# A change to a kernel

A Trainium2 kernel in raw Bass. Each change is traced through the code before it is run; then its result is given, and at the end why.

## The inputs

From the reference program:

~~~python
kernel_name = 'mk_metaformer_d2_conv_nchw128_0a6681'
~~~

The reference program's inputs, by name, type and shape:

~~~text
x: float32 [2, 128, 64, 64]
L0_conv_b1_offw: float32 [2, 128, 1, 1]
L0_conv_b1_offb: float32 [2]
L0_conv_b1_modw: float32 [1, 128, 1, 1]
L0_conv_b1_modb: float32 [1]
L0_conv_b1_regw: float32 [256, 128, 1, 1]
L0_conv_b1_gng: float32 [256]
L0_conv_b1_gnb: float32 [256]
L0_conv_b2_offw: float32 [2, 128, 1, 1]
L0_conv_b2_offb: float32 [2]
L0_conv_b2_modw: float32 [1, 128, 1, 1]
L0_conv_b2_modb: float32 [1]
L0_conv_b2_regw: float32 [256, 128, 1, 1]
L0_conv_b2_gng: float32 [256]
L0_conv_b2_gnb: float32 [256]
L0_conv_b3_offw: float32 [18, 128, 3, 3]
L0_conv_b3_offb: float32 [18]
L0_conv_b3_modw: float32 [9, 128, 3, 3]
L0_conv_b3_modb: float32 [9]
L0_conv_b3_regw: float32 [256, 128, 3, 3]
L0_conv_b3_gng: float32 [256]
L0_conv_b3_gnb: float32 [256]
L0_conv_b4_offw: float32 [98, 128, 7, 7]
L0_conv_b4_offb: float32 [98]
L0_conv_b4_modw: float32 [49, 128, 7, 7]
L0_conv_b4_modb: float32 [49]
L0_conv_b4_regw: float32 [256, 128, 7, 7]
L0_conv_b4_gng: float32 [256]
L0_conv_b4_gnb: float32 [256]
L0_conv_pool_w: float32 [256, 128, 1, 1]
L0_conv_pool_gng: float32 [256]
L0_conv_pool_gnb: float32 [256]
L0_conv_fuse_w: float32 [128, 1280, 1, 1]
L0_conv_fuse_gng: float32 [128]
L0_conv_fuse_gnb: float32 [128]
L0_ffn_router_w: float32 [128, 8]
L0_ffn_router_b: float32 [8]
L0_ffn_expert_w: float32 [8, 128, 128]
L0_ffn_expert_b: float32 [8, 128]
L1_conv_in_proj_w: float32 [512, 128]
L1_conv_dwconv_w: float32 [512, 1, 5, 5]
L1_conv_conv1d_w: float32 [256, 1, 4]
L1_conv_conv1d_b: float32 [256]
L1_conv_x_proj_w: float32 [40, 256]
L1_conv_dt_proj_w: float32 [256, 8]
L1_conv_dt_proj_b: float32 [256]
L1_conv_A_log: float32 [256, 16]
L1_conv_D: float32 [256]
L1_conv_out_proj_w: float32 [128, 256]
L1_conv_ca_fc1_w: float32 [16, 256]
L1_conv_ca_fc2_w: float32 [256, 16]
L1_conv_sa_conv_w: float32 [1, 2, 7]
L1_ffn_gate_w: float32 [64, 128]
L1_ffn_gate_b: float32 [64]
L1_ffn_weight1: float32 [64, 129, 512]
L1_ffn_weight2: float32 [64, 513, 128]
~~~

## The kernel

This version passes the check below. Parts that the changes do not touch are left out, as marked.

~~~python
from contextlib import ExitStack
import numpy as np
import concourse.bass as bass
from concourse import mybir
ALU = mybir.AluOpType
ACT = mybir.ActivationFunctionType
F32 = mybir.dt.float32
I32 = mybir.dt.int32
AX_X = mybir.AxisListType.X
P = 128
B = 2
H = W = 64
# ... lines 13 to 17 left out
GROUPS = TILES // TPG
# ... lines 19 to 22 left out
BRANCHES = [("b4", 7), ("b3", 3), ("b1", 1), ("b2", 1)]
TAPS_OF = [k * k for _, k in BRANCHES]
TAPS = sum(TAPS_OF)
FIRST_TAP = [sum(TAPS_OF[:i]) for i in range(len(BRANCHES))]
# ... lines 27 to 70 left out
def table_writer(sp, tables, t):
# ... lines 72 to 84 left out
    def image(b, part, index):
        count = TILES // B // TABLE_PARTS
        r, v, h = index // 4, index // 2 % 2, index % 2
# ... lines 88 to 103 left out
    for tap in work[part * share:(part + 1) * share]:
# ... lines 105 to 149 left out
def image_norm(nc, ident, d, tables, t, fu):
# ... lines 151 to 155 left out
    with ExitStack() as ctx:
# ... lines 157 to 178 left out
        def _(sp):
# ... lines 180 to 193 left out
            for part in range(TABLE_PARTS):
                sp.wait_ge(normed, (part + 1) * (GPB // TABLE_PARTS))
                for index in range(8):
                    image(0, part, index)
# ... lines 198 to 227 left out
        def _(dve):
# ... lines 229 to 231 left out
            for g in range(GROUPS):
# ... lines 233 to 240 left out
                dve.sem_inc(moments, 1)
# ... lines 242 to 249 left out
                dve.sem_inc(normed, 1)
# ... lines 251 to 295 left out
SLOTS_IN = len(BRANCHES) + 1
COLS_GN = SLOTS_IN * HALVES
TERMS = len(BRANCHES) * HALVES
# ... lines 299 to 317 left out
def deformable(nc, d, ident, tables, t, fu, xp_dram, y_dram, stats_sb, mean_sb):
# ... lines 319 to 337 left out
    LAST_TAP = [t0 + taps - 1 for t0, taps in zip(FIRST_TAP, TAPS_OF)]
    VT = TPG // 2
    AT = TPG - VT
    LAG = 2
    BEHIND = 1
    ROWS = SPAN // W
    with ExitStack() as ctx:
# ... lines 345 to 351 left out
        index_sb = sb("index", [P, 2, TAPS, TPG], I32)
# ... lines 353 to 404 left out
        acc_free = sem("acc_free")
        y_counted = sem("y_counted")
        y_free = sem("y_free")
        stored = [sem(f"stored{br}") for br in range(len(BRANCHES))]
# ... lines 409 to 419 left out
        def group_loop(eng, unit, after=lambda g, ring, tap: None):
# ... lines 421 to 435 left out
        def _(sp):
            _, image = table_writer(sp, tables, t)
            def load_strip(b, gl):
                row = slice(gl * ROWS, gl * ROWS + STRIP_ROWS) if isinstance(gl, int) else bass.ds(gl * ROWS, STRIP_ROWS)
                sp.dma_start(strip[:], xp_dram[:, b, row, :]).then_inc(strip_loaded, 16)
            def load_tap(g, tap, pair):
                sp.wait_ge(multiplied, g * TAPS + tap + 3)
                at = slice(tap, tap + 1) if isinstance(tap, int) else bass.ds(tap, 1)
                sp.dma_start(tapw[pair][:].unsqueeze(1), d["tap_w"][:, at, :]).then_inc(tap_loaded[pair], 16)
            def store(b, gl, br):
                at = slice(gl * SPAN, (gl + 1) * SPAN) if isinstance(gl, int) else bass.ds(gl * SPAN, SPAN)
                sp.wait_ge(acc_free, (b * GPB + gl) * len(BRANCHES) + br + 4)
                for h in range(HALVES):
                    sp.dma_start(y_dram[br][b, h, :, at], y_sb[br][:, h, :]).then_inc(stored[br], 16)
            def settle(b, gl, br):
                sp.wait_ge(stored[br], (b * GPB + gl + 1) * (16 * HALVES))
                sp.sem_inc(y_free, 1)
# ... lines 453 to 460 left out
            def serve(b, gl, nb, ngl):
                g = b * GPB + gl
                first = LAG if g > 0 else LAG + 6 * SLOTS
                for tap in range(LAG, first):
                    load_tap(g, tap, tap % 2)
                    at = tap - LAG - 2
# ... lines 467 to 478 left out
                for rounds in (LOOPS[LAG] if g > 0 else 0, LOOPS[LAG + SLOTS * LOOPS[LAG]]) if g < LOOPED else ():
# ... lines 480 to 485 left out
                for tap in range(tap, TAPS):
                    load_tap(g, tap, tap % 2)
                    hidden(g, tap)
                    if tap == LAST_TAP[0] + 5:
# ... lines 490 to 492 left out
                for tap in range(LAG):
                    load_tap(g + 1, tap, tap % 2)
                    hidden(g + 1, tap)
                for br in range(1, len(BRANCHES)):
                    store(b, gl, br)
                for br in range(1, len(BRANCHES)):
                    settle(b, gl, br)
            for tap in range(LAG):
# ... lines 501 to 505 left out
            sp.sem_inc(y_free, 2 * len(BRANCHES))
# ... lines 507 to 511 left out
        def _(pool):
            def unit(g, ring, use, tap, slot, pair):
                n = g * TAPS + tap
                if g == GPB and isinstance(tap, int) and tap == 0:
# ... lines 516 to 518 left out
                pool.sem_inc(fetch, 1)
# ... lines 520 to 526 left out
        def _(dve):
# ... lines 528 to 533 left out
            def unit(g, ring, use, tap, slot, pair):
                n = g * TAPS + tap
                if isinstance(tap, int) and tap == 0:
# ... lines 537 to 540 left out
                if not isinstance(tap, int) or tap + 2 < TAPS:
                    deal(ring, tap + 2, (slot + 2) % SLOTS)
                elif g + 1 < GROUPS:
# ... lines 544 to 547 left out
                if not isinstance(tap, int) or tap + SLOTS < TAPS:
                    list_rows(ring, tap + SLOTS, slot)
                elif g + 1 < GROUPS:
# ... lines 551 to 562 left out
                nc.vector.tensor_tensor(sampled[pair][:], left, part_ps[:, :, 1, :], ALU.add).then_inc(summed, 1)
# ... lines 564 to 571 left out
            def count(g, br):
                done = g * len(BRANCHES) + br
                dve.wait_ge(acc_free, done + 4)
                for h in range(HALVES):
                    nc.vector.bn_stats(stats_sb[:, br, h, bass.ds((g + 1) * 6, 6)],
                                       y_sb[br][:, h, :]).then_inc(y_counted, 1)
# ... lines 578 to 612 left out
            def factors(c):
# ... lines 614 to 625 left out
                dve.sem_inc(raw_free, 1)
            def weights(c, ring):
# ... lines 628 to 634 left out
                dve.sem_inc(weight_ready, 1)
# ... lines 636 to 653 left out
            def hidden(at):
                v = nc.vector
                f, k = fusing(at, 8)
                if at == 1:
                    dve.wait_ge(y_counted, 1 + 2 * HALVES * (len(BRANCHES) - 1) + GPB * len(BRANCHES) * HALVES)
# ... lines 659 to 665 left out
                    dve.sem_inc(spread, 1)
                elif at == 4:
# ... lines 668 to 673 left out
                elif at == 7:
                    dve.wait_ge(meant, 3)
                    v.tensor_tensor(gmv[:, :, 1], gmv[:, :, 1], aside_ps[:, 0:COLS_GN], ALU.add).then_inc(spread, 1)
                elif at == 9:
# ... lines 678 to 685 left out
                elif k == 0:
# ... lines 687 to 689 left out
                elif at == FUSED_AT:
                    dve.wait_ge(fused_counted, GPB)
                    v.bn_aggr(mvf[:], stats_f[:]).then_inc(spread, 1)
                elif at == FUSED_AT + 2:
# ... lines 694 to 699 left out
                elif at == FUSED_AT + 5:
                    dve.wait_ge(meant, 6)
                    v.tensor_tensor(gmf[:, 1:2], gmf[:, 1:2], aside_ps[:, 0:1], ALU.add).then_inc(spread, 1)
                elif at == FUSED_AT + 8:
# ... lines 704 to 723 left out
            dve.sem_inc(summed, SLOTS)
# ... lines 725 to 728 left out
            for tap in range(2):
                deal(0, tap, tap)
            dve.sem_inc(y_counted, 1 + HALVES * (len(BRANCHES) - 1))
            for b in range(B):
                nc.vector.tensor_reduce(total[:, b:b + 1], fu.xpad[:, b, HALO:HALO + H, HALO:HALO + W],
                                        mybir.AxisListType.XY, ALU.add).then_inc(reduced, 1)
            dve.wait_ge(reduced, B)
            nc.vector.tensor_scalar(mean_sb[:], total[:], 1.0 / L, None, ALU.mult).then_inc(averaged, 1)
            group_loop(dve, unit, after)
            for late in range(1, len(BRANCHES)):
                count(GROUPS - 1, late)
            dve.wait_ge(y_counted, HALVES * ((GROUPS + 2) * len(BRANCHES) - 2) + 1)
        @block.tensor
        def _(pe):
            pe.sem_inc(turned, 2)
            pe.sem_inc(multiplied, 4)
            def turn(g, tap, pair):
                n = g * TAPS + tap
                pe.wait_ge(operand, n + 1)
                pe.wait_ge(summed, n + SLOTS + 1)
                for j in range(TPG):
                    t = nc.tensor.transpose(turn_ps[:, j * TILE:(j + 1) * TILE], sampled[pair][:, j, :],
                                            ident[:])
                t.then_inc(turned, 1)
            def multiply(g, tap, pair, use, first=False, last=False, br=0):
                n = g * TAPS + tap
                pe.wait_ge(tap_loaded[pair], (use + 1) * 16)
                pe.wait_ge(operand, n + 2)
                if first:
                    pe.wait_ge(acc_free, g * len(BRANCHES) + br + 3)
                for h in range(HALVES):
                    m = nc.tensor.matmul(acc_ps[:, h, :], tapw[pair][:, h * P:(h + 1) * P],
                                         turned_sb[pair][:], start=first, stop=last, skip_group_check=not (first or last))
                m.then_inc(multiplied, 1)
            def known(g, tap):
                br = max(i for i, t0 in enumerate(FIRST_TAP) if t0 <= tap)
                multiply(g, tap, tap % 2, g * (TAPS // 2) + tap // 2, tap == FIRST_TAP[br], tap == LAST_TAP[br], br)
            pe.wait_ge(cleared, CLEARS)
            def hidden(at):
                f, k = fusing(at, 1)
                if at == 0:
                    pe.wait_ge(sorted_out, GROUPS * TPG * SORTS)
                    pe.wait_ge(fu.loaded, 16 * fu.LOADS)
                    pe.wait_ge(averaged, 1)
                    for h in range(HALVES):
                        m = nc.tensor.matmul(aside_ps[:, h:h + 1], fu.pool_w[:, h * P:(h + 1) * P], mean_sb[:, 0:1],
                                             start=True, stop=True)
                    m.then_inc(meant, 1)
                elif at == 3:
                    pe.wait_ge(spread, 1)
                    nc.tensor.matmul(aside_ps[:, 0:2 * COLS_GN], fu.average[:], mvs[:].rearrange("p c k -> p (c k)"),
                                     start=True, stop=True).then_inc(meant, 1)
                elif at == 6:
                    pe.wait_ge(spread, 2)
                    nc.tensor.matmul(aside_ps[:, 0:COLS_GN], fu.average[:], apart[:],
                                     start=True, stop=True).then_inc(meant, 1)
                elif at == 11:
                    pe.wait_ge(rooted, 1 + HALVES)
                    for h in range(HALVES):
                        m = nc.tensor.matmul(aside_ps[:, 0:1], fu.fuse_w[:, TERMS + h, :], pooled[:, h:h + 1],
                                             start=(h == 0), stop=(h == HALVES - 1))
                    m.then_inc(meant, 1)
                elif k is not None and k < TERMS // 2:
                    pe.wait_ge(term_active, f * TERMS + 2 * k + 2)
                    if k == 0:
                        pe.wait_ge(rooted, 4)
                        if f > 0:
                            pe.wait_ge(fused_done, f)
                    for i in (2 * k, 2 * k + 1):
                        m = nc.tensor.matmul(aside_ps[:], fu.fuse_w[:, i, :], fu.terms[i], start=i == 0,
                                             stop=i == TERMS - 1, skip_group_check=0 < i < TERMS - 1)
                    m.then_inc(terms_summed, 1)
                elif at == FUSED_AT + 1:
                    pe.wait_ge(spread, 5)
                    nc.tensor.matmul(aside_ps[:, 0:2], fu.average_f[:], mvf[:], start=True, stop=True)\
                        .then_inc(meant, 1)
                elif at == FUSED_AT + 4:
                    pe.wait_ge(spread, 6)
                    nc.tensor.matmul(aside_ps[:, 0:1], fu.average_f[:], apart[:, 0:1], start=True, stop=True)\
                        .then_inc(meant, 1)
# ... lines 809 to 814 stand in the diff
                        if c == 1:
                            begin = LAG + 1
# ... lines 817 to 829 stand in the diff
            act.wait_ge(cleared, CLEARS)
            def stage(c, half, shifts=range(KMAX)):
                row = half * (STRIP_ROWS - HALF_ROWS)
                if c == 1:
                    shift_rows(nc, t, fu.xpad[:, 0, ROWS + row:ROWS + row + HALF_ROWS, :], shifts)
                    return
                if shifts[0] == 0:
                    act.wait_ge(strip_loaded, 16 * (c - 1))
                shift_rows(nc, t, strip[:, row:row + HALF_ROWS, :], shifts)
                if half == 1 and shifts[-1] == KMAX - 1:
                    act.wait_ge(t.patched, 2 * KMAX * (c + 1))
                    act.sem_inc(strip_free, 1)
            def weigh(g, use, tap, slot):
                act.wait_ge(dealt, g * TAPS + tap + 1)
                act.wait_ge(gathered[slot], (use + 1) * (16 * TPG))
                for v in range(4):
                    if v == 2:
                        act.wait_ge(summed, g * TAPS + tap + SLOTS)
                    for j in range(VT, TPG):
                        src = corners[slot][:, j, v, :]
                        dst = src if v < 2 else part_ps[:, j, v - 2, :]
                        nc.scalar.activation(dst, src, ACT.Copy,
                                             scale=share[slot][:, j - VT, v:v + 1]).then_inc(weighed_a, 1)
            def operands(g, tap, pair):
                n = g * TAPS + tap
                act.wait_ge(multiplied, n + 3)
                act.wait_ge(turned, n + 3)
                nc.scalar.activation(turned_sb[pair][:], turn_ps[:], ACT.Copy).then_inc(operand, 1)
            def copy_out(g, br):
                done = g * len(BRANCHES) + br
                if done < 0:
                    act.sem_inc(acc_free, 1)
                    return
                if done == 0:
                    act.wait_ge(t.written[1], 16 * TABLE_PUTS)
                act.wait_ge(multiplied, g * TAPS + LAST_TAP[br] + 5)
                act.wait_ge(y_free, done + 1 + len(BRANCHES))
                act.wait_ge(y_counted, counted_before(g, br))
# ... lines 868 to 889 stand in the diff
                    act.wait_ge(spread, 3)
                    nc.scalar.activation(std[:], gmv[:, :, 1], ACT.Sqrt, bias=eps_sb[:]).then_inc(rooted, 1)
                elif at == 10:
                    act.wait_ge(spread, 4)
                    for h in range(HALVES):
                        c = TERMS + h
                        nc.scalar.activation(pooled[:, h:h + 1], mvs[:, c, 0:1], ACT.Relu, bias=shift[:, c:c + 1],
                                             scale=scale[:, c:c + 1]).then_inc(rooted, 1)
                elif at == 13:
                    act.wait_ge(meant, 4)
                    nc.scalar.activation(pooled_part[:], aside_ps[:, 0:1], ACT.Copy).then_inc(rooted, 1)
                elif k is not None and k < TERMS // 2:
                    if k == 0:
                        act.wait_ge(rooted, 4)
                    act.wait_ge(terms_loaded[k], (f + 1) * 32)
                    for i in (2 * k, 2 * k + 1):
                        nc.scalar.activation(fu.terms[i], fu.terms[i], ACT.Relu, bias=shift[:, i:i + 1],
                                             scale=scale[:, i:i + 1]).then_inc(term_active, 1)
                elif k == TERMS // 2 + 2:
                    act.wait_ge(terms_summed, (f + 1) * (TERMS // 2))
                    nc.scalar.activation(fu.norm0[:, f * SPAN:(f + 1) * SPAN], aside_ps[:], ACT.Identity,
                                         bias=pooled_part[:]).then_inc(fused_done, 1)
                elif at == FUSED_AT + 7:
                    act.wait_ge(spread, 7)
                    nc.scalar.activation(std[:, 0:1], gmf[:, 1:2], ACT.Sqrt, bias=eps_sb[:]).then_inc(rooted, 1)
            def after(g, ring, tap):
                if g >= LOOPED:
                    hidden(since(g, tap))
                for half, c in ((1, g + 1), (0, g + 2)):
                    if c < GROUPS and tap == SORT_AT[half]:
                        sort(nc, act, t, c, half)
                if g == 0 and tap == 1:
                    sort(nc, act, t, 1, 0)
                    stage(1, 1)
                if g + 2 >= GROUPS:
                    return
                if tap == STAGE_AT[0]:
                    stage(g + 2, 0)
                shift = 2 * (tap - STAGE_AT[1])
# ... lines 929 to 937 stand in the diff
        eps_sb = sb("eps", [P, 1])
        gmean = sb("gmean", [P, cols])
        gvar = sb("gvar", [P, cols])
        apart = sb("apart", [P, cols])
        std = sb("std", [P, cols])
        rstd = sb("rstd", [P, cols])
        ps = [pb(f"ps{i}", [P, 512]) for i in range(3)]
        averaged = sem("averaged")
        steps = sem("steps")
        rooted = sem("rooted")
        squared = sem("squared")
        spread = sem("spread")
        block = ctx.enter_context(nc.Block())
        @block.tensor
        def _(pe):
            nc.tensor.matmul(ps[0][:, 0:cols], average[:], mean[:], start=True, stop=True).then_inc(averaged, 1)
            nc.tensor.matmul(ps[1][:, 0:cols], average[:], var[:], start=True, stop=True).then_inc(averaged, 1)
            pe.wait_ge(squared, 1)
            nc.tensor.matmul(ps[2][:, 0:cols], average[:], apart[:], start=True, stop=True).then_inc(averaged, 1)
        @block.scalar
        def _(act):
            act.wait_ge(spread, 1)
            nc.scalar.activation(std[:], gvar[:], ACT.Sqrt, bias=eps_sb[:]).then_inc(rooted, 1)
        @block.vector
        def _(dve):
            own = Tally(dve, steps)
            own.done(nc.vector.memset(eps_sb[:], eps))
            dve.wait_ge(averaged, 2)
            own.done(nc.vector.tensor_copy(gmean[:], ps[0][:, 0:cols]))
            own.settle()
            own.done(nc.vector.tensor_tensor(apart[:], mean[:], gmean[:], ALU.subtract))
            own.settle()
            nc.vector.tensor_tensor(apart[:], apart[:], apart[:], ALU.mult).then_inc(squared, 1)
            own.done(nc.vector.tensor_copy(gvar[:], ps[1][:, 0:cols]))
            own.settle()
            dve.wait_ge(averaged, 3)
            nc.vector.tensor_tensor(gvar[:], gvar[:], ps[2][:, 0:cols], ALU.add).then_inc(spread, 1)
            dve.wait_ge(rooted, 1)
            own.done(nc.vector.reciprocal(rstd[:], std[:]))
            own.settle()
            own.done(nc.vector.tensor_tensor(scale[:], rstd[:], gamma[:], ALU.mult))
            own.settle()
            own.done(nc.vector.tensor_tensor(apart[:], gmean[:], scale[:], ALU.mult))
            own.settle()
            own.done(nc.vector.tensor_tensor(shift[:], beta[:], apart[:], ALU.subtract))
            own.settle()
EXPERTS = 8
def mix_tokens(nc, d, ident, fu, images, norm, x_dram, out_dram):
    E = EXPERTS
    RING = 6
    GROUPS = len(images) * GPB
    with ExitStack() as ctx:
        sb, pb, sem = tools(nc, ctx, "mx")
        expert_w = sb("expert_w", [P, E * P])
        expert_b = sb("expert_b", [TPG * E, TPG, P])
        router_w = sb("router_w", [P, E])
        router_b = sb("router_b", [P, E])
        number = sb("number", [P, E])
        eps1 = sb("eps1", [P, 1])
        eps2 = sb("eps2", [P, 1])
        x = [sb(f"x{r}", [P, SPAN]) for r in range(RING)]
        nrm1 = [sb(f"nrm1_{s}", [P, TPG, P]) for s in range(2)]
        nrm2 = [sb(f"nrm2_{s}", [P, TPG, P]) for s in range(2)]
        stats1 = sb("stats1", [P, TPG, 6])
        stats2 = sb("stats2", [P, TPG, 6])
        mv1 = sb("mv1", [P, TPG, 2])
        mv2 = sb("mv2", [P, TPG, 2])
        std1 = sb("std1", [P, TPG])
        std2 = sb("std2", [P, TPG])
        rstd1 = sb("rstd1", [P, TPG])
        rstd2 = sb("rstd2", [P, TPG])
        xn = [sb(f"xn{s}", [P, SPAN]) for s in range(2)]
        top_at = sb("top_at", [P, TPG, 8], mybir.dt.uint32)
        logit = sb("logit", [P, TPG, E])
        peak = sb("peak", [P, TPG])
        z = sb("z", [P, TPG, E])
        ez = sb("ez", [P, TPG, E])
        total = sb("total", [P, TPG])
        prob = sb("prob", [P, TPG, E])
        top = sb("top", [P, TPG, 8])
# ... lines 1018 to 1102 left out
        def _(pe):
# ... lines 1104 to 1131 left out
            def turn_back1(g):
# ... lines 1133 to 1135 left out
                elif g >= 1:
# ... lines 1137 to 1251 left out
        def _(dve):
# ... lines 1253 to 1269 left out
            def spread1(g):
# ... lines 1271 to 1277 left out
                dve.sem_inc(moments1, 1)
            def spread2(g):
# ... lines 1280 to 1286 left out
                dve.sem_inc(moments2, 1)
            def norm1(g):
# ... lines 1289 to 1297 left out
                dve.sem_inc(normed1, 1)
            def norm2(g):
# ... lines 1300 to 1308 left out
                dve.sem_inc(normed2, 1)
# ... lines 1310 to 1352 left out
            def finish(g):
                dve.wait_ge(accumulated, TPG * (g + 1))
                v.tensor_tensor(x[g % RING][:], x[g % RING][:], out_ps[:], ALU.add).then_inc(mixed, 1)
            for i in rounds():
# ... lines 1357 to 1376 left out
                if real(i):
                    finish(i)
# ... lines 1379 to 1493 left out
class SampleTiles:
    def __init__(self, nc, ctx):
# ... lines 1496 to 1504 left out
        self.outs = sb("outs", [P, len(BRANCHES), HALVES, SPAN])
        self.conv_ps = pb("conv_ps", [P, 2, 256])
        self.y = [self.outs[:, br] for br in range(len(BRANCHES))]
# ... lines 1508 to 1537 left out
def project_and_filter(nc, d, ident, norm, u_dram, total_sb, peak_sb, ztotal_sb, zpeak_sb):
# ... lines 1539 to 1544 left out
    BEHIND = 4
# ... lines 1546 to 1551 left out
    with ExitStack() as ctx:
# ... lines 1553 to 1618 left out
        def _(pe):
# ... lines 1620 to 1651 left out
            for m in range(CHUNKS):
# ... lines 1653 to 1655 left out
                if m >= BEHIND:
                    turn(m - BEHIND)
            for m in range(CHUNKS - BEHIND, CHUNKS):
                turn(m)
        @block.scalar
        def _(act):
# ... lines 1662 to 1703 left out
            for m in range(CHUNKS):
# ... lines 1705 to 1708 left out
                if m >= BEHIND:
                    add_up(m - BEHIND)
                scale(m)
            for m in range(CHUNKS - BEHIND, CHUNKS):
                add_up(m)
        @block.vector
        def _(dve):
# ... lines 1716 to 1724 left out
            for first in range(0, CHUNKS, 2):
                both = (first, first + 1)
                for k, tap in enumerate(v_taps[:-1]):
# ... lines 1728 to 1736 left out
                    if k in PEAK_AT and first >= BEHIND and is_z(first - BEHIND):
                        peak_z(first - BEHIND + PEAK_AT.index(k))
# ... lines 1739 to 1742 left out
                for m in both:
                    dve.wait_ge(steps, own.n - 1 if m == first else own.n)
                    dve.sem_inc(joined, 1)
# ... lines 1746 to 1757 left out
            for m in range(CHUNKS - BEHIND, CHUNKS):
# ... lines 1759 to 2102 left out
def scan(nc, tag, d, b, ident, delta_sb, dut_sb, bt_sb, c_dram):
# ... lines 2104 to 2107 left out
    with ExitStack() as ctx:
# ... lines 2109 to 2172 left out
        def _(pool):
            pool.sem_inc(read_done, RING)
# ... lines 2175 to 2186 left out
        def _(dve):
            v = nc.vector
            dve.sem_inc(scanned, RING)
# ... lines 2190 to 2192 left out
            def keep_carry(u, n, h, r):
                dve.wait_ge(scanned, u + 1 + RING)
                dve.sem_inc(settled, 1)
# ... lines 2196 to 2203 left out
            def advance(ch, n, s):
                k = ch * STATES + n
                for h in range(HALVES):
# ... lines 2207 to 2216 left out
                    elif not isinstance(n, int) or n > 0:
                        keep_carry(u - 1, n - 1, 1, 2 * (1 - s) + 1)
                    elif ch > 0:
                        keep_carry(u - 1, STATES - 1, 1, 3)
                    if isinstance(n, int) and n == 0 and ch > 0:
                        keep_y(ch - 1, h)
                if not isinstance(n, int) or n + 2 < STATES:
                    multiply(ch, n + 2, s)
                elif ch + 1 < CHUNKS:
# ... lines 2226 to 2234 left out
        def _(pe):
            pe.sem_inc(turned, RING)
            pe.sem_inc(added, RING)
# ... lines 2238 to 2247 left out
            def gather(ch, n, s, h):
                u = (ch * STATES + n) * HALVES + h
                first = isinstance(n, int) and n == 0
                last = isinstance(n, int) and n == STATES - 1
# ... lines 2252 to 2260 left out
            def step(ch, n, s):
                k = ch * STATES + n
                ends = isinstance(n, int) and n == STATES - 1 and ch == CHUNKS - 1
                if not ends:
                    turn(k + 1, 1 - s, 0)
                if not isinstance(n, int) or n > 0:
                    gather(ch, n - 1, 1 - s, 1)
                elif ch > 0:
# ... lines 2269 to 2274 left out
            for ch in range(CHUNKS):
                states(pe, ch, step)
            gather(CHUNKS - 1, STATES - 1, 1, 1)
def gate_and_project(nc, tag, d, b, ident, xs_sb, yt_sb, u_dram, gate_dram, x_dram, x):
    with ExitStack() as ctx:
# ... lines 2280 to 2321 left out
        def _(dve):
# ... lines 2323 to 2340 left out
            def finish(c):
                dve.wait_ge(product, c + 1)
                dve.wait_ge(x_loaded[c // 2], 16)
                v.tensor_tensor(x[:, cols(c)], x[:, cols(c)], out_ps[c % 2][:], ALU.add).then_inc(summed, 1)
            weigh(0)
            dve.wait_ge(w_loaded, 32)
            for c in range(GPB):
# ... lines 2348 to 2350 left out
                if c >= 1:
                    finish(c - 1)
            finish(GPB - 1)
# ... lines 2354 to 2385 left out
def convolutions(nc, d, ident, x2, out):
    def scratch(name, shape):
        return nc.dram_tensor(name, shape, F32, kind="Internal").ap()
    y_dram = [scratch(f"y_{n}", [B, HALVES, P, L]) for n, _ in BRANCHES]
# ... lines 2390 to 2393 left out
    with ExitStack() as ctx:
        sb, _, _ = tools(nc, ctx, "l1")
        conv1_sb = sb("conv1", [P, HALVES, B, CONV1])
        with ExitStack() as c1:
            sb1, _, _ = tools(nc, c1, "l1b")
            stats_sb = sb1("stats", [P, len(BRANCHES), HALVES, (GROUPS + 1) * 6])
# ... lines 2400 to 2439 left out
def norm_and_choose(nc, d, ident, x, tok_sb, chosen, pooled_sb, w1, w2, w_loaded, bias1, bias_loaded):
# ... lines 2441 to 2446 left out
    with ExitStack() as ctx:
# ... lines 2448 to 2613 left out
        def _(dve):
            v = nc.vector
            own = Tally(dve, steps)
            def count(k):
# ... lines 2618 to 2624 left out
                dve.sem_inc(moments, 1)
            def normalise(k):
# ... lines 2627 to 2634 left out
                dve.sem_inc(normed, 1)
# ... lines 2636 to 2663 left out
def specialists(nc, d, ident, pooled_sb, back_sb, w1, w2, w_loaded, bias1, bias_loaded):
    ROWS = B * EPG
    with ExitStack() as ctx:
# ... lines 2667 to 2741 left out
        def _(dve):
# ... lines 2743 to 2750 left out
            dve.sem_inc(pre_done, 2)
            dve.sem_inc(out_done, 2)
# ... lines 2753 to 2772 left out
        def _(act):
            act.sem_inc(active, 2)
# ... lines 2775 to 2843 left out
def shape_constants():
# ... lines 2845 to 2847 left out
    for _, k in BRANCHES:
        for tap in range(k * k):
# ... lines 2850 to 2854 left out
def laid_out(i):
# ... lines 2856 to 2861 left out
    d["ob"] = np.concatenate([bias_columns(i[f"{c}{n}_offb"], i[f"{c}{n}_modb"]) for n, _ in BRANCHES])[None]
    d["base"], d["rowb"] = shape_constants()
    d["tap_w"] = np.concatenate([i[f"{c}{n}_regw"].reshape(O, P, -1).transpose(1, 2, 0) for n, _ in BRANCHES], 1)
    order = [["b1", "b2", "b3", "b4"].index(n) for n, _ in BRANCHES] + [4]
    fw = i[c + "fuse_w"][:, :, 0, 0].reshape(P, SLOTS_IN, HALVES, P)[:, order]
    d["fuse_w"] = fw.transpose(3, 1, 2, 0).reshape(P, SLOTS_IN * HALVES, P)
    for out, key in (("gn_gamma", "gng"), ("gn_beta", "gnb")):
        g = np.stack([i[f"{c}{n}_{key}"] for n, _ in BRANCHES] + [i[f"{c}pool_{key}"]])
# ... lines 2870 to 2923 left out
~~~

## The check

Each version is built for the chip and then run in the instruction-level simulator with its race detector on. The run must end, and the outputs must be finite and agree with the reference within bounds. A version can fail by a data race, a semaphore race, a deadlock, NaN or inf, wrong values, a read of memory that it has not written, or a refusal by the build. The simulator fills memory that was never written with NaN and refuses most reads of bytes that still belong to an earlier tile. The race detector takes semaphore waits and drains, with what follows from them, as order. Queue order serves between TensorE's matmuls and transposes, except in the row-tile case below; on another engine it does not order a compute instruction's write after an earlier compute instruction's read, whatever the distance. It also counts as data races, when nothing orders them, two engines on one PSUM bank and 32-partition quadrant, reads included; two matmuls from different row tiles of one tiling mode into one bank and quadrant; and two Pool instructions in which different Q7 cores both read or both write the same 16 partitions, the cores being counted from each operand's start partition. A wait on an engine's compute instruction covers its earlier compute instructions. Most reads of SBUF or PSUM bytes last written under another tensor's name are refused, padding included.

## Change 1, to the kernel above

~~~diff
--- before.py
+++ after.py
@@ -809,6 +809,10 @@
             convolve(nc, pe, t, 1, 0, 0, 1)
             for g in range(GROUPS):
                 for tap in range(TAPS):
+                    if tap >= BEHIND:
+                        known(g, tap - BEHIND)
+                    elif g > 0:
+                        known(g - 1, TAPS + tap - BEHIND)
                     turn(g, tap, tap % 2)
                     for half, c in ((0, g + 2), (1, g + 1), (1, g + 2)):
                         begin, end = CONV_AT[half]
@@ -817,13 +821,9 @@
                         at = tap - TAPS if half == 1 and c == g + 2 else tap
                         if c < GROUPS and begin <= at < end:
                             convolve(nc, pe, t, c, half, at - begin, end - begin)
-                    if tap >= LAG:
-                        known(g, tap - LAG)
-                    elif g > 0:
-                        known(g - 1, TAPS + tap - LAG)
                     if g >= LOOPED:
                         hidden(since(g, tap))
-            for tap in range(TAPS - LAG, TAPS):
+            for tap in range(TAPS - BEHIND, TAPS):
                 known(GROUPS - 1, tap)
         @block.scalar
         def _(act):
@@ -868,22 +868,16 @@
                 nc.scalar.activation(y_sb[br][:], acc_ps[:], ACT.Copy).then_inc(acc_free, 1)
             def counted_before(g, br):
                 return HALVES * ((g + 1) * len(BRANCHES) + br - 1) + 1
-            def finish(g, step):
-                if step < BEHIND:
-                    operands(g, TAPS - BEHIND + step, (TAPS - BEHIND + step) % 2)
-                elif g + 1 < GROUPS:
-                    operands(g + 1, step - BEHIND, (step - BEHIND) % 2)
-                copy_out(g, len(BRANCHES) - 3 + step)
-                if step == LAG - 1:
-                    copy_out(g, len(BRANCHES) - 1)
             def unit(g, ring, use, tap, slot, pair):
                 weigh(g, use, tap, slot)
-                if isinstance(tap, int) and tap < LAG:
-                    finish(g - 1, tap)
-                    return
-                operands(g, tap - BEHIND, 1 - pair)
-                if isinstance(tap, int) and tap - LAG - 1 in LAST_TAP:
-                    copy_out(g, LAST_TAP.index(tap - LAG - 1))
+                if isinstance(tap, int) and tap < BEHIND:
+                    operands(g - 1, TAPS - BEHIND + tap, 1 - pair)
+                else:
+                    operands(g, tap - BEHIND, 1 - pair)
+                if isinstance(tap, int) and tap <= BEHIND:
+                    copy_out(g - 1, len(BRANCHES) - 1 - BEHIND + tap)
+                if isinstance(tap, int) and tap - BEHIND - 1 in LAST_TAP:
+                    copy_out(g, LAST_TAP.index(tap - BEHIND - 1))
             def hidden(at):
                 f, k = fusing(at, 0)
                 if at == 8:
@@ -929,9 +923,11 @@
                 if 0 <= shift < KMAX:
                     stage(g + 2, 1, range(shift, min(shift + 2, KMAX)))
             stage(1, 0)
+            act.sem_inc(acc_free, BEHIND)
             group_loop(act, unit, after)
-            for step in range(LAG):
-                finish(GROUPS - 1, step)
+            operands(GROUPS - 1, TAPS - BEHIND, (TAPS - BEHIND) % 2)
+            for br in range(len(BRANCHES) - 1 - BEHIND, len(BRANCHES)):
+                copy_out(GROUPS - 1, br)
 def group_moments(nc, tag, average, mean, var, gamma, beta, scale, shift, cols, eps):
     with ExitStack() as ctx:
         sb, pb, sem = tools(nc, ctx, tag)
~~~

### Trace

1. Hunks in order.
 - PE loop: `known` moves from after `turn`/`convolve` at distance `LAG` (2) to before `turn` at distance `BEHIND` (1), and the tail covers tap 59 only. It touches acc_ps, tapw, turned_sb, operand, tap_loaded, acc_free and multiplied.
 - ACT `finish` is removed. `unit` does `operands` for the previous tap on every trip. `copy_out` moves to `LAST_TAP + 2`, with branches 2 and 3 at taps 0 and 1 of the next group. It touches turn_ps, turned_sb, acc_ps, y_sb, operand and acc_free.
 - ACT prologue gains `act.sem_inc(acc_free, BEHIND)`. The epilogue becomes one `operands` and two `copy_out`.

2. Constants. The branches give TAPS_OF = [49, 9, 1, 1], so TAPS = 60, FIRST_TAP = [0, 49, 58, 59] and LAST_TAP = [48, 57, 58, 59]. Multiplied starts at 4 and turned at 2. After matmul n, multiplied is n+5. After turn n, turned is n+3. Write n = 60g + tap.

3. Where does operand get its first count? ACT unit(0, tap 0) has tap < 1, so it runs `operands(-1, 59, 1 - pair)` with pair 0, giving buffer 1. There n = -1, so it waits multiplied >= 2 and turned >= 2, both preset. Operand becomes 1. The old `finish(-1, 0)` made the same call. Unit(0, 1) runs `operands(0, 0, 0)` and operand becomes 2. After operands(n), operand is n+2.

4. First PE trips. At g=0 tap 0 there is no known, and turn(0) waits operand >= 1 and summed >= SLOTS+1. At tap 1, known(0) waits `operand, n + 2` = 2, which is operands(0), issued by ACT in unit 1 and needing turned >= 3, from turn(0). Then turn(1) waits operand >= 2, the same value. Known(n-1) therefore adds no operand wait that turn(n) lacks.

5. Can operands(n) overwrite a buffer that a matmul still reads? It waits `multiplied, n + 3`, which is matmul n-2, the last reader of the same parity. On PE, matmul n-2 comes at tap n-1, before turn(n), so the wait can be met. For n = 30: multiplied >= 33, matmul 28 gives 33. Turn(n+1) into turn_ps waits operand >= n+2, the completion of operands(n). Both the write after read and the read after write are closed by completion counts.

6. acc_free presets. Old: copy_out(-1, 1), (-1, 2), (-1, 3) gave three. New: the prologue gives 1, tap 0 gives copy_out(-1, 4-1-1+0 = 2) with done = -2, and tap 1 gives copy_out(-1, 3) with done = -1. Both take the `done < 0` branch, so the total is 3. The matmul known(0, 0) waits 3 at PE tap 1, and ACT reaches that in unit(0, 1). All of these increments precede the first real copy, and ACT alone increments the semaphore in the printed lines. The early increment follows `act.wait_ge(cleared, CLEARS)`, so a count(-1, 1) released by it still sits behind the clears.

7. Branch edge at tap 49. PE tap 50 runs known(49), first, which waits acc_free >= 4g+4, meaning copy_out(g, 0). ACT unit 50: weigh(50), operands(49), then 50-2 = 48 is in LAST_TAP, so copy_out(g, 0). That copy waits multiplied >= 60g+53, from matmul 48 at PE tap 49. Weigh(50) needs summed of tap 49. Nothing here needs PE past turn(49). No cycle, and acc_ps is read between matmul 48 and matmul 49 under two semaphores.

8. Edges at the group end. PE tap 59 runs known(58), which waits 4g+5; ACT unit 59 gives copy_out(g, 1) as 57 is in LAST_TAP, after matmul 57 of PE tap 58. PE (g+1, 0) runs known(g, 59), waiting 4g+6; ACT (g+1, 0) does operands(g, 59) and copy_out(g, 2), which waits matmul 58. PE (g+1, 1) runs known(g+1, 0), waiting 4g+7; ACT (g+1, 1) does operands(g+1, 0) and copy_out(g, 3), which waits matmul (g, 59). Each copy appears once and in branch order.

9. Could tap 50 fall inside a runtime loop, where `isinstance(tap, int)` is false and the copy would vanish? LOOPS and group_loop are left out. The passing code needed integer tap 51 for copy_out(g, 0), so looping stops by 51. SP shows loops starting at LAG = 2 in steps of SLOTS, with `LAG + SLOTS * LOOPS[LAG]` as the next start. The buffer pair is a fixed index, so SLOTS must be even, and an end of the form 2 + even, at most 51, is at most 50. Tap 50 is then unrolled. This rests on the printed start points, as the body of group_loop is unseen.

10. y_sb reuse. Copy_out(done) waits y_free >= done+5. With a preset of 8, that is settlement of done-4. For y_counted, `counted_before` gives 2·done+7. The preset is 7. The final wait is 8·GROUPS+13 while the preset and 4·GROUPS counts give 8·GROUPS+7, so six more come from count(-1, 1..3), whose calls are left out. The wait is then count(done-4). Copies one tap earlier still trail these by most of a group: settle(g-1, 3) precedes load_tap(g, 2), long before copy_out(g, 0) at tap 50.

11. SP against the tighter PE. Load_tap(n) waits multiplied >= n+3, matmul n-2, so tapw pair reuse is safe. Does a store block a load that PE needs first? SP issues loads (g+1, 0) and (g+1, 1), then stores and settles 1..3, then load (g+1, 2). Store 3 needs copy_out(g, 3) at ACT (g+1, 1), which needs matmul (g, 59) and turn(g+1, 0) only. PE wants load (g+1, 2) at tap 3. That closes. Store 0 sits at SP tap 53 and needs ACT tap 50; also met. SP's other hidden waits are left out.

12. `done == 0` waits t.written[1] at tap 50 instead of 51. SP's unrolled stretch of group 0 ends at LAG + 6·SLOTS, and its table lines are left out. ACT tap 50 needs nothing of PE past tap 49, whose loads SP has to issue anyway, so a one-tap shift looks harmless unless puts are issued at the very end.

13. Hidden work on PE still follows known and turn. The new prerequisite of hidden(tap) is matmul tap-1, whose operand and copy come from ACT's `unit`, ahead of ACT's `after` for that tap. No reversed wait arises. aside_ps is untouched by `known`. Convolve keeps its place after turn.

14. Tail. PE leaves the loop with known(58) done at tap 59, then known(59) waits copy_out(G-1, 2) and operands(G-1, 59). ACT epilogue: operands(G-1, 59, 1), then range(2, 4) copies 2 and 3. Copy 2 waits matmul 58, already issued. Copy 3 waits matmul 59. Stores and DVE's late counts get all 4·GROUPS copies.

15. Weighing. No operand is new, and no space changes. The riskiest access is the first matmul of a branch overwriting acc_ps one tap sooner, closed by `pe.wait_ge(acc_free, g * len(BRANCHES) + br + 3)` against copy_out at LAST_TAP + 2. The remaining risk is the loop bound and unseen SP waits, which would show as a hang. The forecast is a pass.

Verdict before the run: it passes the check (chance of passing: 86 in 100).

### Result

The version passed the check. It also gave the right result on a Trainium2 chip.

## Why change 1 passed

A near version deadlocked:

~~~text
DeadlockException: Deadlock detected!
simulate(): machine quiescent with 16 timeline(s) still parked — deadlock:
  Core 0: ACT waits for PE, PE waits for ACT.
  The program has branches, so an instruction said to be still to come may never run.
  Core 0: ACT is stuck at I-35642 (Activation, kernel.py:857): df_turned (Sem134) is 3 and must be >= 4. PE I-22621 (Matmult, kernel.py:750) would add 1, but comes 6 instructions after I-22614, where PE is stuck; 958 more instructions would add to it.
[cut]
~~~

From that version to this one:

~~~diff
--- before.py
+++ after.py
@@ -924,4 +924,5 @@
                     stage(g + 2, 1, range(shift, min(shift + 2, KMAX)))
             stage(1, 0)
+            act.sem_inc(acc_free, BEHIND)
             group_loop(act, unit, after)
             operands(GROUPS - 1, TAPS - BEHIND, (TAPS - BEHIND) % 2)
~~~

The easiest place to break was the start-up count of `acc_free`. The PE code makes a branch's first matmul wait for `g * len(BRANCHES) + br + 3`, so `known(0, 0)` needs 3. Before the change, `finish(-1, ...)` supplied three increments through `copy_out` for branches 1, 2 and 3. The new `unit` calls `copy_out` only for branches 2 and 3 before group 0, which gives 2. The line `act.sem_inc(acc_free, BEHIND)` supplies the third.

The near version lacks only that line. Its ACT is stuck because `df_turned` "is 3 and must be >= 4". That is `operands(0, 1, ...)`, which waits `turned >= n + 3` with n = 1. The preset 2 plus `turn(0)` make 3. `turn(1)` would add the fourth, but PE now runs `known(0, 0)` before it. PE is stuck 6 instructions earlier, likely at the `acc_free >= 3` wait, since its own line is cut. ACT could add more only after group 0's real copies, so the cycle never opens.

With the offset restored, each branch's first matmul waits for the copy of the branch before it: 4g+4, 4g+5, 4g+6 and then 4g+7. Each copy waits `multiplied >= 60g + LAST_TAP + 5`, so `acc_ps` is neither overwritten early nor read early. The rule is semaphore counting, from the code.

The trace in hindsight. The forecast was right. Step 6 decided it by recounting 1 + 1 + 1 = 3 against the wait of `known(0, 0)`; steps 7 and 8 carried the offset through the branch edges.

Step 11 is false in "needs matmul (g, 59) and turn(g+1, 0) only". ACT's unit (g+1, 1) first runs `weigh`, with waits on `dealt`, `gathered[slot]` and `summed`, and the copy also waits `y_free` and `y_counted`.

Steps 9, 10, 11 and 12 rest partly on left-out lines: the body of `group_loop`, the calls of `count`, SP's store of branch 0 and its table puts. The pass settles in the simulator that none of them hangs or races; the separate correct chip run shows a right result there.

To carry over. When a change shortens a software pipeline's lag and drops prologue calls that also gave a semaphore its starting credits, recount those credits against the first wait, and check that the waiting engine does not now wait ahead of work the other engine needs.
